# A change to a kernel

A Trainium2 kernel in raw Bass. Each change is traced through the code before it is run; then its result is given, and at the end why.

## The inputs

From the reference program:

~~~python
kernel_name = 'mk_gnn_resnorm_d2_gnn_r8_3d297f'
~~~

The reference program's inputs, by name, type and shape:

~~~text
x: float32 [6250, 256]
src: int32 [100000]
dst: int32 [100000]
L0_gnn_Wq: float32 [256, 256]
L0_gnn_Wk: float32 [256, 256]
L0_gnn_Wv: float32 [256, 256]
L0_gnn_ln_g: float32 [256]
L0_gnn_ln_b: float32 [256]
L0_gnn_W1: float32 [256, 1024]
L0_gnn_b1: float32 [1024]
L0_gnn_prelu_alpha: float32 [1024]
L0_gnn_W2: float32 [1024, 256]
L0_gnn_b2: float32 [256]
L1_gnn_W: float32 [256, 256]
L1_gnn_b: float32 [256]
~~~

## The kernel

This version passes the check below. Parts that the changes do not touch are left out, as marked.

~~~python
from contextlib import ExitStack
import concourse.bass as bass
from concourse import mybir
ALU = mybir.AluOpType
ACT = mybir.ActivationFunctionType
AX = mybir.AxisListType
F32 = mybir.dt.float32
BF16 = mybir.dt.bfloat16
I32 = mybir.dt.int32
P = 128
N_NODES, F, HEADS = 6250, 256, 8
DH = F // HEADS
N_EDGES = 100000
HID = 4 * F
HC = HID // P
FC = F // P
BIG = 1.0e30
EPS = 1e-5
WINS = -(-N_NODES // P)
WINS_PAD = WINS + 1
NODES_PAD = WINS_PAD * P
NO_NODE = WINS * P
TILES = -(-N_EDGES // P)
TROWS = 112
TPR = -(-TILES // TROWS)
TILES_PAD = TROWS * TPR
CHUNKS = 16
GS = 4
RING = 4
LAP = GS * RING
SLOTS = -(-(TILES + WINS - 1) // (CHUNKS * GS)) * CHUNKS * GS
SLOTS_TAB = -(-SLOTS // P) * P
SC = SLOTS_TAB // P
LAPS = SLOTS // LAP
PER_CHUNK = SLOTS // CHUNKS
CPOS = PER_CHUNK * P
AW = F + HEADS + 1
assert SLOTS % LAP == 0 and SLOTS_TAB >= SLOTS + LAP and TILES_PAD >= TILES
def wait(eng, sem, value):
    if not isinstance(value, int) or value > 0:
        eng.wait_ge(sem, value)
# ... lines 42 to 46 left out
class Shared:
    def __init__(self, nc, life):
        self.nc, self.life = nc, life
    def sb(self, name, shape, dt, life):
        return life.enter_context(self.nc.sbuf_tensor(name, shape, dt))
    def ps(self, name, shape, dt, life):
        return life.enter_context(self.nc.psum_tensor(name, shape, dt))
    def sem(self, name):
        return self.life.enter_context(self.nc.semaphore(name))
def build(nc, x, xT, edges, wqkv, ln_g, ln_b, w1, b1, alpha, w2, b2, wT, bl, out):
    with ExitStack() as top:
# ... lines 58 to 60 left out
        e.k_rows = nc.dram_tensor("k_rows", (NODES_PAD, F), F32).ap()
        e.v_rows = nc.dram_tensor("v_rows", (NODES_PAD, F), F32).ap()
        e.x1_rows = nc.dram_tensor("x1_rows", (WINS * P, F), F32).ap()
        e.key_rows = nc.dram_tensor("key_rows", (SLOTS_TAB, P), F32).ap()
# ... lines 65 to 71 left out
        e.ident_f = e.sb("ident_f", [P, P], F32, top)
        e.ident_b = e.sb("ident_b", [P, P], BF16, top)
        e.eps_col = e.sb("eps_col", [P, 1], F32, top)
# ... lines 75 to 84 left out
        e.cnt_rec = e.sb("cnt_rec", [P, WINS], F32, top)
# ... lines 86 to 90 left out
        e.agg = e.sb("agg", [P, WINS_PAD * F], F32, top)
# ... lines 92 to 130 left out
        def _(sp):
            sp.dma_start(ed[:], e.edges.rearrange("(p t) c -> p t c", p=TROWS)).then_inc(ed_in, 16)
            sp.wait_ge(tab_d, 20)
            sp.dma_start(e.key_rows.rearrange("(c p) r -> p c r", p=P), key[:]).then_inc(key_out, 16)
            sp.wait_ge(key_out, 16)
# ... lines 136 to 173 left out
            def step(ins):
                done[0] += 1
                ins.then_inc(tab_d, 1)
                dve.wait_ge(tab_d, done[0])
# ... lines 178 to 250 left out
QB = 5
QLAPS = WINS_PAD // (2 * QB)
Q_SCALE = float(F) ** -0.5
def project(nc, e):
    assert WINS_PAD % (2 * QB) == 0 and Q_SCALE == 2.0 ** -4
    with ExitStack() as ctx:
# ... lines 257 to 276 left out
        def _(sp):
            def load(i, b):
                wait(sp, projected, (2 * i + b - 1) * QB)
                sp.dma_start(xt[:, b], xT_v[:, :, bass.ds((2 * i + b) * (QB * P), QB * P)]).then_inc(xt_in[b], 16)
            def store(i, b):
                sp.wait_ge(kv_copied, (2 * i + b + 1) * QB)
                sp.dma_start(k_v[:, bass.ds((2 * i + b) * QB, QB), :], kv_sb[:, b, :, 0:F]).then_inc(kv_stored[b], 16)
                sp.dma_start(v_v[:, bass.ds((2 * i + b) * QB, QB), :], kv_sb[:, b, :, F:2 * F]).then_inc(kv_stored[b], 16)
            def lap(i, last):
                for b in range(2):
                    store(i, b)
                    if not last:
                        load(i + 1, b)
            sp.dma_start(w_sb[:], e.wqkv.rearrange("(c p) n -> p c n", p=P)).then_inc(w_in, 16)
            load(0, 0)
            load(0, 1)
            laps(sp, lap, QLAPS)
            for b in range(2):
                sp.wait_ge(kv_stored[b], 32 * QLAPS)
        @block.tensor
        def _(pe):
            def lap(i, last):
                for b in range(2):
                    pe.wait_ge(xt_in[b], 16 * (i + 1))
                    for m in range(QB):
                        done = (2 * i + b) * QB + m
                        par = (b * QB + m) % 2
                        wait(pe, kv_copied, done - 1)
                        wait(pe, q_lo, done - 1)
                        for c in range(FC):
                            pe.matmul(ps_kv[:, par, :], xt[:, b, c, m * P:(m + 1) * P], w_sb[:, c, 0:2 * F],
                                      start=(c == 0), stop=(c == FC - 1))
                        for c in range(FC):
                            mm = pe.matmul(ps_q[:, par, 0:F], xt[:, b, c, m * P:(m + 1) * P], w_sb[:, c, 2 * F:],
                                           start=(c == 0), stop=(c == FC - 1))
                        mm.then_inc(projected, 1)
            pe.wait_ge(w_in, 16)
            laps(pe, lap, QLAPS)
        @block.scalar
        def _(act):
            def lap(i, last):
                for b in range(2):
                    wait(act, kv_stored[b], 32 * i)
                    for m in range(QB):
                        done = (2 * i + b) * QB + m
                        par = (b * QB + m) % 2
                        act.wait_ge(projected, done + 1)
                        act.activation(kv_sb[:, b, m, :], ps_kv[:, par, :], ACT.Copy).then_inc(kv_copied, 1)
                        act.activation(e.q_parts[:, bass.ds(done * (3 * F), F)], ps_q[:, par, 0:F], ACT.Copy,
                                       scale=Q_SCALE).then_inc(q_hi, 1)
            laps(act, lap, QLAPS)
        @block.vector
        def _(dve):
            def lap(i, last):
                for t in range(2 * QB):
                    done = 2 * QB * i + t
                    par = t % 2
                    at = done * (3 * F)
                    dve.wait_ge(q_hi, done + 1)
                    dve.scalar_tensor_tensor(q_rest[:, par], ps_q[:, par, 0:F], Q_SCALE,
                                             e.q_parts[:, bass.ds(at, F)], ALU.mult, ALU.subtract).then_inc(q_less_hi, 1)
                    dve.wait_ge(q_less_hi, done + 1)
                    dve.tensor_scalar(e.q_parts[:, bass.ds(at + F, F)], q_rest[:, par], 1.0, None,
                                      ALU.mult).then_inc(q_mid, 1)
                    dve.wait_ge(q_mid, done + 1)
                    dve.tensor_tensor(e.q_parts[:, bass.ds(at + 2 * F, F)], q_rest[:, par],
                                      e.q_parts[:, bass.ds(at + F, F)], ALU.subtract).then_inc(q_lo, 1)
            laps(dve, lap, QLAPS)
def edge_scores(nc, e):
    with ExitStack() as ctx:
# ... lines 347 to 363 left out
        def _(pool):
            def lap(i, last):
                for g in range(RING):
                    n = i * RING + g
                    pool.wait_ge(staged, n + 1)
                    wait(pool, multiplied, n - RING + 1)
                    pool.sem_inc(pool_turns, 1)
                    for j in range(GS):
                        pool.indirect_dma_start(out=k_buf[:, g, j, :], out_offset=None, in_=e.k_rows[:, :],
                                                in_offset=bass.IndirectOffsetOnAxis(ap=e.stage[:, g, j:j + 1], axis=0)
                                                ).then_inc(rows_in[g], 16)
            laps(pool, lap, LAPS)
        @block.scalar
        def _(act):
            def stage_group(i, g):
                act.activation(e.stage[:, g, :], e.src_idx[:, bass.ds(i * LAP + g * GS, GS)],
                               ACT.Copy).then_inc(staged, 1)
            def lap(i, last):
                for g in range(RING):
                    n = i * RING + g
                    act.wait_ge(hot_turned, n + 1)
                    wait(act, q_picked, n - 1)
                    act.activation(hot_t[:, g % 2], ps_hot[:, g % 2, 0:GS, :], ACT.Copy).then_inc(hot_t_copied, 1)
                    if g == 0:
                        wait(act, rows_in[RING - 1], 16 * GS * i)
                        stage_group(i, RING - 1)
                    elif not last:
                        act.wait_ge(rows_in[g - 1], 16 * GS * (i + 1))
                        stage_group(i + 1, g - 1)
            for g in range(RING - 1):
                stage_group(0, g)
            laps(act, lap, LAPS)
        @block.vector
        def _(dve):
            def make_hot(i, g):
                wait(dve, hot_turned, i * RING + g - RING + 1)
                for j in range(GS):
                    ins = dve.tensor_scalar(hot[:, g, j, :], e.iota_b[:],
                                            e.dst_loc[:, bass.ds(i * LAP + g * GS + j, 1)], None, ALU.is_equal)
                ins.then_inc(hot_made, 1)
            def lap(i, last):
                for g in range(RING):
                    n = i * RING + g
                    dve.wait_ge(rows_in[g], 16 * GS * (i + 1))
                    dve.wait_ge(q_picked, n + 1)
                    dve.tensor_tensor(prod[:, g % 2], k_buf[:, g], ps_q[:, g % 2], ALU.mult).then_inc(multiplied, 1)
                    if g < 2:
                        make_hot(i, g + 2)
                    elif not last:
                        make_hot(i + 1, g - 2)
                    dve.wait_ge(multiplied, n + 1)
                    dve.tensor_reduce(e.score[:, bass.ds(n * (GS * HEADS), GS * HEADS)],
                                      prod[:, g % 2].rearrange("p j (h d) -> p (j h) d", d=DH),
                                      AX.X, ALU.add).then_inc(scored, 1)
            make_hot(0, 0)
            make_hot(0, 1)
            laps(dve, lap, LAPS)
        @block.tensor
        def _(pe):
            win_regs = [pe.alloc_register(f"pick_at{j}") for j in range(GS)]
            def turn(i, g):
                n = i * RING + g
                pe.wait_ge(hot_made, n + 1)
                wait(pe, hot_t_copied, n - 1)
                for j in range(GS):
                    mm = pe.transpose(ps_hot[:, g % 2, j, :], hot[:, g, j, :], e.ident_b[:])
                mm.then_inc(hot_turned, 1)
            def lap(i, last):
                for g in range(RING):
                    n = i * RING + g
                    if g < RING - 1:
                        turn(i, g + 1)
                    elif not last:
                        turn(i + 1, 0)
                    pe.reg_load(win_regs, e.q_at[0:1, bass.ds(n * GS, GS)])
                    pe.wait_ge(hot_t_copied, n + 1)
                    wait(pe, multiplied, n - 1)
                    for j in range(GS):
                        at = pe.snap(win_regs[j], min_val=0, max_val=(WINS_PAD - 1) * 3 * F)
                        for part in range(3):
                            mm = pe.matmul(ps_q[:, g % 2, j, :], hot_t[:, g % 2, j, :],
                                           e.q_parts[:, bass.ds(at + part * F, F)],
                                           start=(part == 0), stop=(part == 2))
                    mm.then_inc(q_picked, 1)
            turn(0, 0)
            laps(pe, lap, LAPS)
def edge_softmax(nc, e):
    QUADS = PER_CHUNK // 4
    with ExitStack() as ctx:
        key = e.sb("key_t", [P, CPOS], F32, ctx)
        cut = e.sb("cut", [P, CPOS + 1], F32, ctx)
# ... lines 455 to 478 left out
        def _(sp):
            for h in range(HEADS):
                sp.dma_start(key[h * CHUNKS:(h + 1) * CHUNKS, :],
                             e.key_rows[0:SLOTS, :].rearrange("(c s) r -> c (s r)", c=CHUNKS)).then_inc(key_in, 16)
        @block.gpsimd
        def _(pool):
            for n in range(QUADS):
                pool.tensor_copy(packed[:, 4 * n:4 * n + 4], score_v[:, 4 * n:4 * n + 4]).then_inc(s_packed, 1)
        @block.tensor
        def _(pe):
            for n in range(QUADS):
                pe.wait_ge(s_packed, n + 1)
                if n >= 4:
                    pe.wait_ge(s_copied, n - 3)
                for j in range(4):
                    mm = pe.transpose(ps_t[:, n % 4, j, :], packed[:, 4 * n + j].rearrange("p h c -> p (h c)"),
                                      e.ident_f[:])
                mm.then_inc(s_turned, 1)
            pe.wait_ge(spread_made, 1)
            pe.matmul(ps_c[:, 0:4 * CHUNKS], e.head_eq[:], spread[:].rearrange("p a c -> p (a c)"),
                      start=True, stop=True).then_inc(spread_done, 1)
            pe.wait_ge(m_made, 1)
            pe.wait_ge(s_copied, QUADS)
            for n in range(QUADS):
                if n >= 4:
                    pe.wait_ge(m_taken, n - 3)
                for j in range(4):
                    mm = pe.transpose(ps_t[:, n % 4, j, :], score_t[:, (4 * n + j) * P:(4 * n + j + 1) * P],
                                      e.ident_f[:])
                mm.then_inc(m_turned, 1)
        @block.scalar
        def _(act):
            for n in range(QUADS):
                act.wait_ge(s_turned, n + 1)
                act.activation(score_t[:, 4 * n * P:4 * (n + 1) * P], ps_t[:, n % 4].rearrange("p j r -> p (j r)"),
                               ACT.Copy).then_inc(s_copied, 1)
            act.wait_ge(m_taken, QUADS)
            act.activation(e.score[:], e.score[:], ACT.Exp).then_inc(exp_done, 1)
        @block.vector
        def _(dve):
            done = [0]
            def step(ins):
                done[0] += 1
                ins.then_inc(chunk_d, 1)
                dve.wait_ge(chunk_d, done[0])
            dve.wait_ge(key_in, 16 * HEADS)
# ... lines 525 to 536 left out
            dve.tensor_tensor(spread[:], ends[:].unsqueeze(2).to_broadcast([P, 4, CHUNKS]),
                              e.chunk_sel[:].unsqueeze(1).to_broadcast([P, 4, CHUNKS]), ALU.mult).then_inc(spread_made, 1)
            dve.wait_ge(spread_done, 1)
            step(dve.tensor_copy(allc[:].rearrange("p a c -> p (a c)"), ps_c[:, 0:4 * CHUNKS]))
# ... lines 541 to 547 left out
            dve.tensor_tensor_scan(score_t[:, ::-1], cut[:, CPOS:0:-1], run[:, ::-1], edge_max[:, 1:2],
                                   ALU.add, ALU.max).then_inc(m_made, 1)
            for n in range(QUADS):
                dve.wait_ge(m_turned, n + 1)
                sv = score_v[:, 4 * n:4 * n + 4]
                dve.tensor_tensor(sv, sv, ps_t[:, n % 4].rearrange("p j (h c) -> p j h c", c=CHUNKS),
                                  ALU.subtract).then_inc(m_taken, 1)
def segment_sums(nc, e, what, rows, sums, width, sums_at):
    msg = what == "msg"
    with ExitStack() as ctx:
# ... lines 558 to 572 left out
        def _(pool):
            def lap(i, last):
                for g in range(RING):
                    n = i * RING + g
                    pool.wait_ge(staged, n + 1)
                    if msg:
                        wait(pool, weighed_made, n - RING + 1)
                    else:
                        wait(pool, summed, GS * (n - RING + 1))
                    pool.sem_inc(pool_turns, 1)
                    for j in range(GS):
                        pool.indirect_dma_start(out=r_buf[:, g, j, :], out_offset=None, in_=rows[:, :],
                                                in_offset=bass.IndirectOffsetOnAxis(ap=e.stage[:, g, j:j + 1], axis=0)
                                                ).then_inc(rows_in[g], 16)
            laps(pool, lap, LAPS)
        @block.scalar
        def _(act):
            def stage_group(i, g):
                act.activation(e.stage[:, g, :], e.src_idx[:, bass.ds(i * LAP + g * GS, GS)],
                               ACT.Copy).then_inc(staged, 1)
            def lap(i, last):
                for g in range(RING):
                    n = i * RING + g
                    if g == 0:
                        wait(act, rows_in[RING - 1], 16 * GS * i)
                        stage_group(i, RING - 1)
                    elif not last:
                        act.wait_ge(rows_in[g - 1], 16 * GS * (i + 1))
                        stage_group(i + 1, g - 1)
                    if msg:
                        wait(act, summed, GS * (n - 1))
                        act.activation(weighed[:, g % 2, :, F:F + HEADS],
                                       e.score[:, bass.ds(n * (GS * HEADS), GS * HEADS)].rearrange(
                                           "p (j h) -> p j h", h=HEADS), ACT.Copy).then_inc(exps_put, 1)
            for g in range(RING - 1):
                stage_group(0, g)
            laps(act, lap, LAPS)
        @block.vector
        def _(dve):
            at_regs = [dve.alloc_register(f"{what}_at{j}") for j in range(GS)]
            def make_hot(i, g, j):
                if j == 0:
                    wait(dve, summed, GS * (i * RING + g - 1))
                ins = dve.tensor_scalar(hot[:, g % 2, j, :], e.iota_f[:],
                                        e.dst_loc[:, bass.ds(i * LAP + g * GS + j, 1)], None, ALU.is_equal)
                ins.then_inc(hot_made, 1)
            def weigh(i, g):
                n = i * RING + g
                dve.wait_ge(rows_in[g], 16 * GS * (i + 1))
                wait(dve, summed, GS * (n - 1))
                dve.tensor_tensor(
                    weighed[:, g % 2, :, 0:F].rearrange("p j (h d) -> p j h d", d=DH),
                    r_buf[:, g].rearrange("p j (h d) -> p j h d", d=DH),
                    e.score[:, bass.ds(n * (GS * HEADS), GS * HEADS)].rearrange(
                        "p (j h) -> p j h", h=HEADS).unsqueeze(3).to_broadcast([P, GS, HEADS, DH]),
                    ALU.mult).then_inc(weighed_made, 1)
            def add(i, g, j):
                n = i * RING + g
                if j == 0:
                    dve.reg_load(at_regs, sums_at[0:1, bass.ds(n * GS, GS)])
                at = dve.snap(at_regs[j], min_val=0, max_val=(WINS_PAD - 1) * width)
                dve.wait_ge(summed, GS * n + j + 1)
                wait(dve, added, GS * n + j)
                dst = sums[:, bass.ds(at, width)]
                dve.tensor_tensor(dst, dst, ps_sum[:, g % 2, j, 0:width], ALU.add).then_inc(added, 1)
            def lap(i, last):
                for g in range(RING):
                    if msg:
                        weigh(i, g)
                    for j in range(GS):
                        if g < RING - 1:
                            make_hot(i, g + 1, j)
                        elif not last:
                            make_hot(i + 1, 0, j)
                        if g > 0:
                            add(i, g - 1, j)
                        elif not isinstance(i, int) or i > 0:
                            add(i - 1, RING - 1, j)
            dve.memset(sums[:], 0.0).then_inc(cleared, 1)
            if msg:
                dve.memset(weighed[:, :, :, AW - 1:AW], 1.0).then_inc(cleared, 1)
            dve.wait_ge(cleared, 2 if msg else 1)
            for j in range(GS):
                make_hot(0, 0, j)
            laps(dve, lap, LAPS)
            for j in range(GS):
                add(LAPS - 1, RING - 1, j)
        @block.tensor
        def _(pe):
            def lap(i, last):
                for g in range(RING):
                    n = i * RING + g
                    if msg:
                        pe.wait_ge(cleared, 2)
                        pe.wait_ge(exps_put, n + 1)
                        pe.wait_ge(weighed_made, n + 1)
                    else:
                        pe.wait_ge(rows_in[g], 16 * GS * (i + 1))
                    pe.wait_ge(hot_made, GS * (n + 1))
                    wait(pe, added, GS * (n - 1))
                    for j in range(GS):
                        data = weighed[:, g % 2, j, :] if msg else r_buf[:, g, j, :]
                        pe.matmul(ps_sum[:, g % 2, j, 0:width], hot[:, g % 2, j, :], data,
                                  start=True, stop=True).then_inc(summed, 1)
            laps(pe, lap, LAPS)
PAIRS = -(-WINS // 2)
NLAPS = (PAIRS - 1) // 2
assert 2 * NLAPS == PAIRS - 1 and WINS % 2 == 1
def pair_laps(eng, body):
    body(0, 0, 2)
    body(1, 1, 2)
    with eng.Fori(1, NLAPS) as i:
        body(2 * i, 0, 2)
        body(2 * i + 1, 1, 2)
    body(PAIRS - 1, 0, 1)
LN_STEPS = 7
def layer_norm(dve, step, dst, src, mv, stats, nw, settled, var_ready, std_ready, count):
    for w in range(nw):
        step(dve.bn_stats(stats[:, w, :], src[:, w, :]), w == nw - 1)
    dve.sem_inc(settled, 1)
    for w in range(nw):
        step(dve.bn_aggr(mv[:, w, 0:2], stats[:, w, :]), w == nw - 1)
    dve.sem_inc(var_ready, 1)
    dve.wait_ge(std_ready, count)
    step(dve.reciprocal(mv[:, 0:nw, 3:4], mv[:, 0:nw, 2:3]))
    for w in range(nw):
        step(dve.tensor_scalar(dst[:, w, :], src[:, w, :], mv[:, w, 0:1], mv[:, w, 3:4],
                               ALU.subtract, ALU.mult), w == nw - 1)
def root(act, mv, nw, eps_col, var_ready, std_ready, count):
    act.wait_ge(var_ready, count)
    act.activation(mv[:, 0:nw, 2:3], mv[:, 0:nw, 1:2], ACT.Sqrt, bias=eps_col).then_inc(std_ready, 1)
def node_ffn(nc, e):
    with ExitStack() as ctx:
        w1_sb = e.sb("w1_sb", [P, FC, HID], F32, ctx)
        w2_sb = e.sb("w2_sb", [P, HC, F], F32, ctx)
        cols = e.sb("cols", [P, 3, HC], F32, ctx)
        neg = e.sb("neg", [P, 2, HC], F32, ctx)
        rows = e.sb("rows", [P, 3, F], F32, ctx)
        x_in = e.sb("x_in", [P, 2, 2, F], F32, ctx)
        rst = e.sb("rst", [P, 2, 2, F], F32, ctx)
        rst_t = e.sb("rst_t", [P, 2, FC, 2 * P], F32, ctx)
        relu_p = e.sb("relu_p", [P, 4, 2 * P], F32, ctx)
        relu_n = e.sb("relu_n", [P, 4, 2 * P], F32, ctx)
        hid = e.sb("hid", [P, HC, 2 * P], F32, ctx)
        zr = e.sb("zr", [P, 2, HEADS], F32, ctx)
        t0 = e.sb("t0", [P, 2, F], F32, ctx)
        mv = e.sb("mv", [P, 2, 4], F32, ctx)
        stats = e.sb("stats", [P, 2, 6], F32, ctx)
        ps_tr = e.ps("ps_tr", [P, FC, 2 * P], F32, ctx)
        ps_h = e.ps("ps_h", [P, 4, 512], F32, ctx)
        ps_f = e.ps("ps_f", [P, 2, 512], F32, ctx)
        par_in = e.sem("par_in")
        x_ld = [e.sem("x_ld0"), e.sem("x_ld1")]
        vec_d = e.sem("vec_d")
        rst_made = e.sem("rst_made")
        rst_turned = e.sem("rst_turned")
        rst_copied = e.sem("rst_copied")
        hid_mm = e.sem("hid_mm")
        relu_d = e.sem("relu_d")
        hid_made = e.sem("hid_made")
        ffn_mm = e.sem("ffn_mm")
        x1_made = e.sem("x1_made")
        x1_out = e.sem("x1_out")
        neg_made = e.sem("neg_made")
        var_ready = e.sem("var_ready")
        settled = e.sem("settled")
        std_ready = e.sem("std_ready")
        block = ctx.enter_context(nc.Block())
# ... lines 741 to 744 left out
        def _(sp):
            sp.dma_start(w1_sb[:], e.w1.rearrange("(c p) n -> p c n", p=P)).then_inc(par_in, 16)
            sp.dma_start(w2_sb[:], e.w2.rearrange("(c p) n -> p c n", p=P)).then_inc(par_in, 16)
            for k, col in enumerate((e.b1, e.alpha)):
                sp.dma_start(cols[:, k, :], col).then_inc(par_in, 16)
            for k, row in enumerate((e.ln_g, e.ln_b, e.b2)):
                sp.dma_start(rows[:, k, :], row.to_broadcast([P, F])).then_inc(par_in, 16)
            def body(n, par, nw):
                wait(sp, x1_made, n - 1)
                sp.dma_start(x_in[:, par, 0:nw, :], x_v[:, bass.ds(2 * n, nw), :]).then_inc(x_ld[par], 16)
            pair_laps(sp, body)
        @block.gpsimd
        def _(pool):
            def body(n, par, nw):
                pool.wait_ge(x1_made, n + 1)
                pool.dma_start(x1_v[:, bass.ds(2 * n, nw), :], x1_s[:, bass.ds(2 * n, nw), :]).then_inc(x1_out, 16)
            pair_laps(pool, body)
            pool.wait_ge(x1_out, 16 * PAIRS)
        @block.vector
        def _(dve):
            done = [0]
            def pre(n, par, nw, step):
                a = e.acc[:, bass.ds(2 * n * AW, nw * AW)].rearrange("p (w a) -> p w a", a=AW)
                h = t0[:, 0:nw]
                step(dve.tensor_scalar(zr[:, 0:nw], a[:, :, F:F + HEADS], 0.5, None, ALU.max))
                step(dve.reciprocal(zr[:, 0:nw], zr[:, 0:nw]))
                step(dve.tensor_tensor(h.rearrange("p w (h d) -> p w h d", d=DH),
                                       a[:, :, 0:F].rearrange("p w (h d) -> p w h d", d=DH),
                                       zr[:, 0:nw].unsqueeze(3).to_broadcast([P, nw, HEADS, DH]), ALU.mult))
                dve.wait_ge(x_ld[par], 8 * (n - par) + 16)
                step(dve.tensor_tensor(h, h, x_in[:, par, 0:nw], ALU.add))
                layer_norm(dve, step, h, h, mv, stats, nw, settled, var_ready, std_ready, 3 * n + 1)
                step(dve.tensor_tensor(h, h, rows[:, 0:1, :].to_broadcast([P, nw, F]), ALU.mult))
                dve.tensor_tensor(rst[:, par, 0:nw], h, rows[:, 1:2, :].to_broadcast([P, nw, F]),
                                  ALU.add).then_inc(rst_made, 1)
            def prelu(n, par, nw):
                for hc in range(HC):
                    dve.wait_ge(relu_d, HC * n + hc + 1)
                    if hc == 0:
                        wait(dve, ffn_mm, n)
                    dve.scalar_tensor_tensor(hid[:, hc, 0:nw * P], relu_n[:, hc % 4, 0:nw * P], neg[:, 1, hc:hc + 1],
                                             relu_p[:, hc % 4, 0:nw * P], ALU.mult, ALU.add).then_inc(hid_made, 1)
            def post(n, par, nw, step):
                y = t0[:, 0:nw]
                dve.wait_ge(ffn_mm, n + 1)
                step(dve.tensor_tensor(y, ps_f[:, 0:nw, 0:F], rows[:, 2:3, :].to_broadcast([P, nw, F]), ALU.add))
                step(dve.tensor_tensor(y, y, rst[:, par, 0:nw], ALU.add))
                layer_norm(dve, step, y, y, mv, stats, nw, settled, var_ready, std_ready, 3 * n + 2)
                step(dve.tensor_tensor(y, y, rows[:, 0:1, :].to_broadcast([P, nw, F]), ALU.mult))
                step(dve.tensor_tensor(y, y, rows[:, 1:2, :].to_broadcast([P, nw, F]), ALU.add))
                step(dve.tensor_tensor(y, y, x_in[:, par, 0:nw], ALU.add))
                layer_norm(dve, step, x1_s[:, bass.ds(2 * n, nw), :], y, mv, stats, nw,
                           settled, var_ready, std_ready, 3 * n + 3)
                dve.sem_inc(x1_made, 1)
            def counted(base):
                k = [0]
                def step(ins, last=True):
                    k[0] += 1
                    ins.then_inc(vec_d, 1)
                    if last:
                        dve.wait_ge(vec_d, base + k[0])
                return step
            STEPS = (5 + LN_STEPS) + (5 + 2 * LN_STEPS)
            def body(n, par, nw):
                step = counted(1 + n * STEPS)
                pre(n, par, nw, step)
                prelu(n, par, nw)
                post(n, par, nw, step)
            dve.wait_ge(par_in, 16 * 7)
            dve.tensor_scalar(neg[:], cols[:, 0:2, :], -1.0, None, ALU.mult).then_inc(neg_made, 1)
            a = e.acc[:].rearrange("p (w a) -> p w a", a=AW)
            dve.tensor_scalar(e.cnt_rec[:].unsqueeze(2), a[:, 0:WINS, AW - 1:AW], 1.0, None, ALU.max).then_inc(vec_d, 1)
            dve.wait_ge(vec_d, 1)
            dve.reciprocal(e.cnt_rec[:], e.cnt_rec[:]).then_inc(neg_made, 1)
            dve.wait_ge(neg_made, 2)
            pair_laps(dve, body)
        @block.scalar
        def _(act):
            act.wait_ge(neg_made, 1)
            act.wait_ge(par_in, 16 * 7)
            def body(n, par, nw):
                root(act, mv, nw, e.eps_col[:], var_ready, std_ready, 3 * n + 1)
                act.wait_ge(rst_turned, n + 1)
                act.activation(rst_t[:, par, :, 0:nw * P], ps_tr[:, :, 0:nw * P], ACT.Copy).then_inc(rst_copied, 1)
                for hc in range(HC):
                    act.wait_ge(hid_mm, HC * n + hc + 1)
                    wait(act, hid_made, HC * n + hc - 3)
                    act.activation(relu_p[:, hc % 4, 0:nw * P], ps_h[:, hc % 4, 0:nw * P], ACT.Relu,
                                   bias=cols[:, 0, hc:hc + 1])
                    act.activation(relu_n[:, hc % 4, 0:nw * P], ps_h[:, hc % 4, 0:nw * P], ACT.Relu,
                                   bias=neg[:, 0, hc:hc + 1], scale=-1.0).then_inc(relu_d, 1)
                root(act, mv, nw, e.eps_col[:], var_ready, std_ready, 3 * n + 2)
                root(act, mv, nw, e.eps_col[:], var_ready, std_ready, 3 * n + 3)
            pair_laps(act, body)
        @block.tensor
        def _(pe):
            pe.wait_ge(par_in, 16 * 7)
            def body(n, par, nw):
                pe.wait_ge(rst_made, n + 1)
                for w in range(nw):
                    for c in range(FC):
                        mm = pe.transpose(ps_tr[:, c, w * P:(w + 1) * P], rst[:, par, w, c * P:(c + 1) * P],
                                          e.ident_f[:])
                mm.then_inc(rst_turned, 1)
                pe.wait_ge(rst_copied, n + 1)
                for hc in range(HC):
                    wait(pe, relu_d, HC * n + hc - 3)
                    for c in range(FC):
                        mm = pe.matmul(ps_h[:, hc % 4, 0:nw * P], w1_sb[:, c, hc * P:(hc + 1) * P],
                                       rst_t[:, par, c, 0:nw * P], start=(c == 0), stop=(c == FC - 1))
                    mm.then_inc(hid_mm, 1)
                wait(pe, x1_made, n)
                for hc in range(HC):
                    pe.wait_ge(hid_made, HC * n + hc + 1)
                    for w in range(nw):
                        mm = pe.matmul(ps_f[:, w, 0:F], hid[:, hc, w * P:(w + 1) * P], w2_sb[:, hc, :],
                                       start=(hc == 0), stop=(hc == HC - 1))
                mm.then_inc(ffn_mm, 1)
            pair_laps(pe, body)
def node_out(nc, e):
    with ExitStack() as ctx:
        wt_sb = e.sb("wt_sb", [P, FC, F], F32, ctx)
        bl_row = e.sb("bl_row", [P, 1, F], F32, ctx)
        mean = e.sb("mean", [P, 2, F], F32, ctx)
        mean_t = e.sb("mean_t", [P, FC, 2 * P], F32, ctx)
        y = e.sb("y", [P, 2, F], F32, ctx)
        res = e.sb("res", [P, 2, 2, F], F32, ctx)
        mv = e.sb("mv_o", [P, 2, 4], F32, ctx)
        stats = e.sb("stats_o", [P, 2, 6], F32, ctx)
        ps_tr = e.ps("ps_tro", [P, FC, 2 * P], F32, ctx)
        ps_y = e.ps("ps_y", [P, 2, 512], F32, ctx)
        par_in = e.sem("o_par_in")
        vec_d = e.sem("o_vec_d")
        mean_made = e.sem("mean_made")
        mean_turned = e.sem("mean_turned")
        mean_copied = e.sem("mean_copied")
        y_mm = e.sem("y_mm")
        var_ready = e.sem("o_var_ready")
        settled = e.sem("o_settled")
        std_ready = e.sem("o_std_ready")
        res_made = e.sem("res_made")
        res_out = [e.sem("res_out0"), e.sem("res_out1")]
        block = ctx.enter_context(nc.Block())
        x1_s = e.x1_all[:].rearrange("p (w f) -> p w f", f=F)
        full = (WINS - 1) * P
        out_v = e.out[0:full, :].rearrange("(w p) f -> p w f", p=P)
        @block.sync
        def _(sp):
            sp.dma_start(wt_sb[:], e.wT.rearrange("(c p) n -> p c n", p=P)).then_inc(par_in, 16)
            sp.dma_start(bl_row[:, 0, :], e.bl.to_broadcast([P, F])).then_inc(par_in, 16)
            def body(n, par, nw):
                sp.wait_ge(res_made, n + 1)
                if nw == 2:
                    sp.dma_start(out_v[:, bass.ds(2 * n, 2), :], res[:, par]).then_inc(res_out[par], 16)
                else:
                    rest = N_NODES - full
                    sp.dma_start(e.out[full:N_NODES, :], res[0:rest, par, 0, :]).then_inc(res_out[par], 16)
            pair_laps(sp, body)
            sp.wait_ge(res_out[0], 16 * (NLAPS + 1))
            sp.wait_ge(res_out[1], 16 * NLAPS)
        @block.vector
        def _(dve):
            STEPS = 2 + 7
            def body(n, par, nw):
                base = n * STEPS
                k = [0]
                def step(ins, last=True):
                    k[0] += 1
                    ins.then_inc(vec_d, 1)
                    if last:
                        dve.wait_ge(vec_d, base + k[0])
                for w in range(nw):
                    ins = dve.tensor_scalar(mean[:, w, :], e.agg[:, bass.ds((2 * n + w) * F, F)],
                                            e.cnt_rec[:, bass.ds(2 * n + w, 1)], None, ALU.mult)
                ins.then_inc(mean_made, 1)
                dve.wait_ge(y_mm, n + 1)
                step(dve.tensor_tensor(y[:, 0:nw], ps_y[:, 0:nw, 0:F], bl_row[:].to_broadcast([P, nw, F]), ALU.add))
                step(dve.scalar_tensor_tensor(y[:, 0:nw], y[:, 0:nw], 0.0, x1_s[:, bass.ds(2 * n, nw), :],
                                              ALU.max, ALU.add))
                wait(dve, res_out[par], 8 * (n - par))
                layer_norm(dve, step, res[:, par], y, mv, stats, nw, settled, var_ready, std_ready, n + 1)
                dve.sem_inc(res_made, 1)
            dve.wait_ge(par_in, 32)
            pair_laps(dve, body)
        @block.scalar
        def _(act):
            def body(n, par, nw):
                act.wait_ge(mean_turned, n + 1)
                act.activation(mean_t[:, :, 0:nw * P], ps_tr[:, :, 0:nw * P], ACT.Copy).then_inc(mean_copied, 1)
                root(act, mv, nw, e.eps_col[:], var_ready, std_ready, n + 1)
            pair_laps(act, body)
        @block.tensor
        def _(pe):
            pe.wait_ge(par_in, 32)
            def body(n, par, nw):
                pe.wait_ge(mean_made, n + 1)
                for w in range(nw):
                    for c in range(FC):
                        mm = pe.transpose(ps_tr[:, c, w * P:(w + 1) * P], mean[:, w, c * P:(c + 1) * P], e.ident_f[:])
                mm.then_inc(mean_turned, 1)
                pe.wait_ge(mean_copied, n + 1)
                for w in range(nw):
                    for c in range(FC):
                        mm = pe.matmul(ps_y[:, w, 0:F], mean_t[:, c, w * P:(w + 1) * P], wt_sb[:, c, :],
                                       start=(c == 0), stop=(c == FC - 1))
                mm.then_inc(y_mm, 1)
            pair_laps(pe, body)
_INS = ["x", "xT", "edges", "wqkv", "ln_g", "ln_b", "w1", "b1", "alpha", "w2", "b2", "wT", "bl"]
def kernel(**inputs):
    import numpy as _np
    import concourse.bacc as _bacc
    from concourse.bass_utils import run_bass_kernel_spmd as _run
    g = {k: _np.asarray(v) for k, v in inputs.items()}
# ... lines 958 to 981 left out
    args = [nc.dram_tensor(f"in_{k}", arrays[f"in_{k}"].shape, mybir.dt.from_np(arrays[f"in_{k}"].dtype),
                           kind="ExternalInput").ap() for k in _INS]
    args.append(nc.dram_tensor("out_0", (N_NODES, F), F32, kind="ExternalOutput").ap())
# ... lines 985 to 988 left out
~~~

## The check

Each version is built for the chip and then run in the instruction-level simulator with its race detector on. The run must end, and the outputs must be finite and agree with the reference within bounds. A version can fail by a data race, a semaphore race, a deadlock, NaN or inf, wrong values, a read of memory that it has not written, or a refusal by the build. The simulator fills memory that was never written with NaN and refuses most reads of bytes that still belong to an earlier tile.

## Change 1, to the kernel above

~~~diff
--- before.py
+++ after.py
@@ -679,12 +679,14 @@
 NLAPS = (PAIRS - 1) // 2
 assert 2 * NLAPS == PAIRS - 1 and WINS % 2 == 1
 def pair_laps(eng, body):
-    body(0, 0, 2)
-    body(1, 1, 2)
-    with eng.Fori(1, NLAPS) as i:
-        body(2 * i, 0, 2)
-        body(2 * i + 1, 1, 2)
-    body(PAIRS - 1, 0, 1)
+    body(0, 0, 2, 2)
+    body(1, 1, 2, 2)
+    with eng.Fori(1, NLAPS - 1) as i:
+        body(2 * i, 0, 2, 2)
+        body(2 * i + 1, 1, 2, 2)
+    body(PAIRS - 3, 0, 2, 2)
+    body(PAIRS - 2, 1, 2, 1)
+    body(PAIRS - 1, 0, 1, 0)
 LN_STEPS = 7
 def layer_norm(dve, step, dst, src, mv, stats, nw, settled, var_ready, std_ready, count):
     for w in range(nw):
@@ -711,8 +713,8 @@
         x_in = e.sb("x_in", [P, 2, 2, F], F32, ctx)
         rst = e.sb("rst", [P, 2, 2, F], F32, ctx)
         rst_t = e.sb("rst_t", [P, 2, FC, 2 * P], F32, ctx)
-        relu_p = e.sb("relu_p", [P, 4, 2 * P], F32, ctx)
-        relu_n = e.sb("relu_n", [P, 4, 2 * P], F32, ctx)
+        relu_p = e.sb("relu_p", [P, HC, 2 * P], F32, ctx)
+        relu_n = e.sb("relu_n", [P, HC, 2 * P], F32, ctx)
         hid = e.sb("hid", [P, HC, 2 * P], F32, ctx)
         zr = e.sb("zr", [P, 2, HEADS], F32, ctx)
         t0 = e.sb("t0", [P, 2, F], F32, ctx)
@@ -731,6 +733,7 @@
         relu_d = e.sem("relu_d")
         hid_made = e.sem("hid_made")
         ffn_mm = e.sem("ffn_mm")
+        ffn_read = e.sem("ffn_read")
         x1_made = e.sem("x1_made")
         x1_out = e.sem("x1_out")
         neg_made = e.sem("neg_made")
@@ -749,13 +752,13 @@
                 sp.dma_start(cols[:, k, :], col).then_inc(par_in, 16)
             for k, row in enumerate((e.ln_g, e.ln_b, e.b2)):
                 sp.dma_start(rows[:, k, :], row.to_broadcast([P, F])).then_inc(par_in, 16)
-            def body(n, par, nw):
+            def body(n, par, nw, nxt):
                 wait(sp, x1_made, n - 1)
                 sp.dma_start(x_in[:, par, 0:nw, :], x_v[:, bass.ds(2 * n, nw), :]).then_inc(x_ld[par], 16)
             pair_laps(sp, body)
         @block.gpsimd
         def _(pool):
-            def body(n, par, nw):
+            def body(n, par, nw, nxt):
                 pool.wait_ge(x1_made, n + 1)
                 pool.dma_start(x1_v[:, bass.ds(2 * n, nw), :], x1_s[:, bass.ds(2 * n, nw), :]).then_inc(x1_out, 16)
             pair_laps(pool, body)
@@ -764,6 +767,7 @@
         def _(dve):
             done = [0]
             def pre(n, par, nw, step):
+                root_no = 3 * n - 1 if not isinstance(n, int) or n > 0 else 1
                 a = e.acc[:, bass.ds(2 * n * AW, nw * AW)].rearrange("p (w a) -> p w a", a=AW)
                 h = t0[:, 0:nw]
                 step(dve.tensor_scalar(zr[:, 0:nw], a[:, :, F:F + HEADS], 0.5, None, ALU.max))
@@ -773,28 +777,30 @@
                                        zr[:, 0:nw].unsqueeze(3).to_broadcast([P, nw, HEADS, DH]), ALU.mult))
                 dve.wait_ge(x_ld[par], 8 * (n - par) + 16)
                 step(dve.tensor_tensor(h, h, x_in[:, par, 0:nw], ALU.add))
-                layer_norm(dve, step, h, h, mv, stats, nw, settled, var_ready, std_ready, 3 * n + 1)
+                layer_norm(dve, step, h, h, mv, stats, nw, settled, var_ready, std_ready, root_no)
                 step(dve.tensor_tensor(h, h, rows[:, 0:1, :].to_broadcast([P, nw, F]), ALU.mult))
-                dve.tensor_tensor(rst[:, par, 0:nw], h, rows[:, 1:2, :].to_broadcast([P, nw, F]),
-                                  ALU.add).then_inc(rst_made, 1)
-            def prelu(n, par, nw):
+                step(dve.tensor_tensor(rst[:, par, 0:nw], h, rows[:, 1:2, :].to_broadcast([P, nw, F]), ALU.add))
+                dve.sem_inc(rst_made, 1)
+            def prelu(n, nw):
+                wait(dve, ffn_mm, n)
                 for hc in range(HC):
                     dve.wait_ge(relu_d, HC * n + hc + 1)
-                    if hc == 0:
-                        wait(dve, ffn_mm, n)
-                    dve.scalar_tensor_tensor(hid[:, hc, 0:nw * P], relu_n[:, hc % 4, 0:nw * P], neg[:, 1, hc:hc + 1],
-                                             relu_p[:, hc % 4, 0:nw * P], ALU.mult, ALU.add).then_inc(hid_made, 1)
+                    dve.scalar_tensor_tensor(hid[:, hc, 0:nw * P], relu_n[:, hc, 0:nw * P], neg[:, 1, hc:hc + 1],
+                                             relu_p[:, hc, 0:nw * P], ALU.mult, ALU.add).then_inc(hid_made, 1)
             def post(n, par, nw, step):
                 y = t0[:, 0:nw]
                 dve.wait_ge(ffn_mm, n + 1)
-                step(dve.tensor_tensor(y, ps_f[:, 0:nw, 0:F], rows[:, 2:3, :].to_broadcast([P, nw, F]), ALU.add))
+                dve.tensor_tensor(y, ps_f[:, 0:nw, 0:F], rows[:, 2:3, :].to_broadcast([P, nw, F]),
+                                  ALU.add).then_inc(ffn_read, 1)
+                dve.wait_ge(ffn_read, n + 1)
                 step(dve.tensor_tensor(y, y, rst[:, par, 0:nw], ALU.add))
-                layer_norm(dve, step, y, y, mv, stats, nw, settled, var_ready, std_ready, 3 * n + 2)
+                first = 3 * n + 3 if nw == 2 else 3 * n + 2
+                layer_norm(dve, step, y, y, mv, stats, nw, settled, var_ready, std_ready, first)
                 step(dve.tensor_tensor(y, y, rows[:, 0:1, :].to_broadcast([P, nw, F]), ALU.mult))
                 step(dve.tensor_tensor(y, y, rows[:, 1:2, :].to_broadcast([P, nw, F]), ALU.add))
                 step(dve.tensor_tensor(y, y, x_in[:, par, 0:nw], ALU.add))
                 layer_norm(dve, step, x1_s[:, bass.ds(2 * n, nw), :], y, mv, stats, nw,
-                           settled, var_ready, std_ready, 3 * n + 3)
+                           settled, var_ready, std_ready, first + 1)
                 dve.sem_inc(x1_made, 1)
             def counted(base):
                 k = [0]
@@ -804,12 +810,14 @@
                     if last:
                         dve.wait_ge(vec_d, base + k[0])
                 return step
-            STEPS = (5 + LN_STEPS) + (5 + 2 * LN_STEPS)
-            def body(n, par, nw):
-                step = counted(1 + n * STEPS)
-                pre(n, par, nw, step)
-                prelu(n, par, nw)
-                post(n, par, nw, step)
+            PRE = 6 + LN_STEPS
+            POST = 4 + 2 * LN_STEPS
+            def body(n, par, nw, nxt):
+                if not isinstance(n, int) or n > 0:
+                    post(n - 1, 1 - par, 2, counted(1 + (n + 1) * PRE + (n - 1) * POST))
+                prelu(n, nw)
+                if nxt:
+                    pre(n + 1, 1 - par, nxt, counted(1 + (n + 1) * PRE + n * POST))
             dve.wait_ge(par_in, 16 * 7)
             dve.tensor_scalar(neg[:], cols[:, 0:2, :], -1.0, None, ALU.mult).then_inc(neg_made, 1)
             a = e.acc[:].rearrange("p (w a) -> p w a", a=AW)
@@ -817,35 +825,55 @@
             dve.wait_ge(vec_d, 1)
             dve.reciprocal(e.cnt_rec[:], e.cnt_rec[:]).then_inc(neg_made, 1)
             dve.wait_ge(neg_made, 2)
+            pre(0, 0, 2, counted(1))
             pair_laps(dve, body)
+            post(PAIRS - 1, 0, 1, counted(1 + PAIRS * PRE - 2 - 1 + (PAIRS - 1) * POST))
         @block.scalar
         def _(act):
             act.wait_ge(neg_made, 1)
             act.wait_ge(par_in, 16 * 7)
-            def body(n, par, nw):
-                root(act, mv, nw, e.eps_col[:], var_ready, std_ready, 3 * n + 1)
+            def relus(n, nw, chunks):
+                for hc in chunks:
+                    act.wait_ge(hid_mm, HC * n + hc + 1)
+                    if hc == 0:
+                        wait(act, hid_made, HC * n)
+                    act.activation(relu_p[:, hc, 0:nw * P], ps_h[:, hc % 4, 0:nw * P], ACT.Relu,
+                                   bias=cols[:, 0, hc:hc + 1])
+                    act.activation(relu_n[:, hc, 0:nw * P], ps_h[:, hc % 4, 0:nw * P], ACT.Relu,
+                                   bias=neg[:, 0, hc:hc + 1], scale=-1.0).then_inc(relu_d, 1)
+            def copy_turned(n, par, nw):
                 act.wait_ge(rst_turned, n + 1)
                 act.activation(rst_t[:, par, :, 0:nw * P], ps_tr[:, :, 0:nw * P], ACT.Copy).then_inc(rst_copied, 1)
-                for hc in range(HC):
-                    act.wait_ge(hid_mm, HC * n + hc + 1)
-                    wait(act, hid_made, HC * n + hc - 3)
-                    act.activation(relu_p[:, hc % 4, 0:nw * P], ps_h[:, hc % 4, 0:nw * P], ACT.Relu,
-                                   bias=cols[:, 0, hc:hc + 1])
-                    act.activation(relu_n[:, hc % 4, 0:nw * P], ps_h[:, hc % 4, 0:nw * P], ACT.Relu,
-                                   bias=neg[:, 0, hc:hc + 1], scale=-1.0).then_inc(relu_d, 1)
-                root(act, mv, nw, e.eps_col[:], var_ready, std_ready, 3 * n + 2)
-                root(act, mv, nw, e.eps_col[:], var_ready, std_ready, 3 * n + 3)
+            def take_root(nw, count):
+                root(act, mv, nw, e.eps_col[:], var_ready, std_ready, count)
+            def body(n, par, nw, nxt):
+                later = not isinstance(n, int) or n > 0
+                relus(n, nw, range(0, 3))
+                if later:
+                    take_root(2, 3 * n)
+                relus(n, nw, range(3, 6))
+                if later:
+                    take_root(2, 3 * n + 1)
+                relus(n, nw, range(6, HC))
+                if nxt:
+                    take_root(nxt, 3 * n + 2)
+                    copy_turned(n + 1, 1 - par, nxt)
+            take_root(2, 1)
+            copy_turned(0, 0, 2)
             pair_laps(act, body)
+            take_root(1, 3 * PAIRS - 1)
+            take_root(1, 3 * PAIRS)
         @block.tensor
         def _(pe):
             pe.wait_ge(par_in, 16 * 7)
-            def body(n, par, nw):
+            def turn(n, par, nw):
                 pe.wait_ge(rst_made, n + 1)
                 for w in range(nw):
                     for c in range(FC):
                         mm = pe.transpose(ps_tr[:, c, w * P:(w + 1) * P], rst[:, par, w, c * P:(c + 1) * P],
                                           e.ident_f[:])
                 mm.then_inc(rst_turned, 1)
+            def body(n, par, nw, nxt):
                 pe.wait_ge(rst_copied, n + 1)
                 for hc in range(HC):
                     wait(pe, relu_d, HC * n + hc - 3)
@@ -853,32 +881,36 @@
                         mm = pe.matmul(ps_h[:, hc % 4, 0:nw * P], w1_sb[:, c, hc * P:(hc + 1) * P],
                                        rst_t[:, par, c, 0:nw * P], start=(c == 0), stop=(c == FC - 1))
                     mm.then_inc(hid_mm, 1)
-                wait(pe, x1_made, n)
+                wait(pe, ffn_read, n)
                 for hc in range(HC):
                     pe.wait_ge(hid_made, HC * n + hc + 1)
                     for w in range(nw):
                         mm = pe.matmul(ps_f[:, w, 0:F], hid[:, hc, w * P:(w + 1) * P], w2_sb[:, hc, :],
                                        start=(hc == 0), stop=(hc == HC - 1))
                 mm.then_inc(ffn_mm, 1)
+                if nxt:
+                    turn(n + 1, 1 - par, nxt)
+            turn(0, 0, 2)
             pair_laps(pe, body)
 def node_out(nc, e):
     with ExitStack() as ctx:
         wt_sb = e.sb("wt_sb", [P, FC, F], F32, ctx)
         bl_row = e.sb("bl_row", [P, 1, F], F32, ctx)
-        mean = e.sb("mean", [P, 2, F], F32, ctx)
-        mean_t = e.sb("mean_t", [P, FC, 2 * P], F32, ctx)
+        mean = e.sb("mean", [P, 2, 2, F], F32, ctx)
+        mean_t = e.sb("mean_t", [P, 2, FC, 2 * P], F32, ctx)
         y = e.sb("y", [P, 2, F], F32, ctx)
         res = e.sb("res", [P, 2, 2, F], F32, ctx)
         mv = e.sb("mv_o", [P, 2, 4], F32, ctx)
         stats = e.sb("stats_o", [P, 2, 6], F32, ctx)
-        ps_tr = e.ps("ps_tro", [P, FC, 2 * P], F32, ctx)
-        ps_y = e.ps("ps_y", [P, 2, 512], F32, ctx)
+        ps_tr = e.ps("ps_tro", [P, 2, FC, 2 * P], F32, ctx)
+        ps_y = e.ps("ps_y", [P, 2, 2, 512], F32, ctx)
         par_in = e.sem("o_par_in")
         vec_d = e.sem("o_vec_d")
         mean_made = e.sem("mean_made")
         mean_turned = e.sem("mean_turned")
         mean_copied = e.sem("mean_copied")
         y_mm = e.sem("y_mm")
+        y_read = e.sem("y_read")
         var_ready = e.sem("o_var_ready")
         settled = e.sem("o_settled")
         std_ready = e.sem("o_std_ready")
@@ -892,7 +924,7 @@
         def _(sp):
             sp.dma_start(wt_sb[:], e.wT.rearrange("(c p) n -> p c n", p=P)).then_inc(par_in, 16)
             sp.dma_start(bl_row[:, 0, :], e.bl.to_broadcast([P, F])).then_inc(par_in, 16)
-            def body(n, par, nw):
+            def body(n, par, nw, nxt):
                 sp.wait_ge(res_made, n + 1)
                 if nw == 2:
                     sp.dma_start(out_v[:, bass.ds(2 * n, 2), :], res[:, par]).then_inc(res_out[par], 16)
@@ -904,50 +936,69 @@
             sp.wait_ge(res_out[1], 16 * NLAPS)
         @block.vector
         def _(dve):
-            STEPS = 2 + 7
-            def body(n, par, nw):
-                base = n * STEPS
+            STEPS = 1 + LN_STEPS
+            def take_mean(n, par, nw):
+                wait(dve, mean_turned, n - 1)
+                for w in range(nw):
+                    ins = dve.tensor_scalar(mean[:, par, w, :], e.agg[:, bass.ds((2 * n + w) * F, F)],
+                                            e.cnt_rec[:, bass.ds(2 * n + w, 1)], None, ALU.mult)
+                ins.then_inc(mean_made, 1)
+            def body(n, par, nw, nxt):
                 k = [0]
                 def step(ins, last=True):
                     k[0] += 1
                     ins.then_inc(vec_d, 1)
                     if last:
-                        dve.wait_ge(vec_d, base + k[0])
-                for w in range(nw):
-                    ins = dve.tensor_scalar(mean[:, w, :], e.agg[:, bass.ds((2 * n + w) * F, F)],
-                                            e.cnt_rec[:, bass.ds(2 * n + w, 1)], None, ALU.mult)
-                ins.then_inc(mean_made, 1)
+                        dve.wait_ge(vec_d, n * STEPS + k[0])
+                if nxt:
+                    take_mean(n + 1, 1 - par, nxt)
                 dve.wait_ge(y_mm, n + 1)
-                step(dve.tensor_tensor(y[:, 0:nw], ps_y[:, 0:nw, 0:F], bl_row[:].to_broadcast([P, nw, F]), ALU.add))
+                dve.tensor_tensor(y[:, 0:nw], ps_y[:, par, 0:nw, 0:F], bl_row[:].to_broadcast([P, nw, F]),
+                                  ALU.add).then_inc(y_read, 1)
+                dve.wait_ge(y_read, n + 1)
                 step(dve.scalar_tensor_tensor(y[:, 0:nw], y[:, 0:nw], 0.0, x1_s[:, bass.ds(2 * n, nw), :],
                                               ALU.max, ALU.add))
                 wait(dve, res_out[par], 8 * (n - par))
                 layer_norm(dve, step, res[:, par], y, mv, stats, nw, settled, var_ready, std_ready, n + 1)
                 dve.sem_inc(res_made, 1)
             dve.wait_ge(par_in, 32)
+            take_mean(0, 0, 2)
             pair_laps(dve, body)
         @block.scalar
         def _(act):
-            def body(n, par, nw):
+            def copy_turned(n, par, nw):
                 act.wait_ge(mean_turned, n + 1)
-                act.activation(mean_t[:, :, 0:nw * P], ps_tr[:, :, 0:nw * P], ACT.Copy).then_inc(mean_copied, 1)
+                wait(act, y_mm, n - 1)
+                act.activation(mean_t[:, par, :, 0:nw * P], ps_tr[:, par, :, 0:nw * P],
+                               ACT.Copy).then_inc(mean_copied, 1)
+            def body(n, par, nw, nxt):
+                if nxt:
+                    copy_turned(n + 1, 1 - par, nxt)
                 root(act, mv, nw, e.eps_col[:], var_ready, std_ready, n + 1)
+            copy_turned(0, 0, 2)
             pair_laps(act, body)
         @block.tensor
         def _(pe):
             pe.wait_ge(par_in, 32)
-            def body(n, par, nw):
+            def turn(n, par, nw):
                 pe.wait_ge(mean_made, n + 1)
+                wait(pe, mean_copied, n - 1)
                 for w in range(nw):
                     for c in range(FC):
-                        mm = pe.transpose(ps_tr[:, c, w * P:(w + 1) * P], mean[:, w, c * P:(c + 1) * P], e.ident_f[:])
+                        mm = pe.transpose(ps_tr[:, par, c, w * P:(w + 1) * P], mean[:, par, w, c * P:(c + 1) * P],
+                                          e.ident_f[:])
                 mm.then_inc(mean_turned, 1)
+            def body(n, par, nw, nxt):
+                if nxt:
+                    turn(n + 1, 1 - par, nxt)
                 pe.wait_ge(mean_copied, n + 1)
+                wait(pe, y_read, n - 1)
                 for w in range(nw):
                     for c in range(FC):
-                        mm = pe.matmul(ps_y[:, w, 0:F], mean_t[:, c, w * P:(w + 1) * P], wt_sb[:, c, :],
+                        mm = pe.matmul(ps_y[:, par, w, 0:F], mean_t[:, par, c, w * P:(w + 1) * P], wt_sb[:, c, :],
                                        start=(c == 0), stop=(c == FC - 1))
                 mm.then_inc(y_mm, 1)
+            turn(0, 0, 2)
             pair_laps(pe, body)
 _INS = ["x", "xT", "edges", "wqkv", "ln_g", "ln_b", "w1", "b1", "alpha", "w2", "b2", "wT", "bl"]
 def kernel(**inputs):
~~~

### Trace

**Step 1. Inventory of the hunks.**
- `pair_laps`: bodies gain `nxt`; the loop is `Fori(1, NLAPS - 1)`, with n = 22, 23, 24 peeled.
- `node_ffn` buffers: `relu_p`, `relu_n` grow from 4 to HC chunks; new semaphore `ffn_read`.
- SP and GpSimd bodies: signature only.
- DVE `pre`: `root_no`; the `rst` write becomes a counted step, then `sem_inc(rst_made)`.
- DVE `prelu`, `post`: chunk index `hc`; the `ps_f` read now increments `ffn_read`; root counts change.
- DVE body: `post(n-1)`, `prelu(n)`, `pre(n+1)`, with `PRE`, `POST` bases on `vec_d`; `pre(0)` ahead and `post(24)` behind.
- ACT: relus split into 0-2, 3-5, 6-7, with roots between; the `rst_t` copy moves one pair ahead.
- PE: `turn` moved one pair ahead; `ps_f` is guarded by `ffn_read`.
- `node_out`: `mean`, `mean_t`, `ps_tro`, `ps_y` doubled; `y_read` added; mean, turn and copy run one pair ahead.

**Step 2. Trip coverage.** WINS = ceil(6250/128) = 49, PAIRS = 25, NLAPS = 12. The old loop covered n = 2..23 with i = 1..11. The new one has i = 1..10, so n = 2..21, then 22, 23, 24. `body(PAIRS - 2, 1, 2, 1)` hands nw = 1 to pair 24, and `body(24, 0, 1, 0)` starts nothing further. Every pair occurs once with the right parity.

**Step 3. Do the root counts agree?** `pre(0)` uses 1, as does `take_root(2, 1)`. `pre(1)` uses 3·1-1 = 2; ACT body 0 ends with 3·0+2 = 2. In body 5, `post(4)` uses 15 and 16, and ACT takes 3·5 = 15 and 16; `pre(6)` uses 17, ACT 3·5+2 = 17. `post(24)` has `first = 3 * n + 2` = 74, then 75; ACT closes with 3·25-1 = 74 and 75. All widths agree too.

**Step 4. Can the rotated engines wait on each other in a middle body, n = 5?** PE needs `rst_copied` 6, which ACT body 4 gives after PE's `turn(5)`; `turn(5)` needs `rst_made` 6 from `pre(5)` in DVE body 4. PE's first-layer matmuls need `relu_d` up to 44; ACT relus 0-2 need only `hid_mm` and `hid_made` 40, met by `prelu(4)`. DVE `post(4)` needs `ffn_mm` 5, issued at the end of PE body 4, and roots 15 and 16 sit between relu groups that do not need `prelu(5)`. `ps_h` chunks 4..7 need `relu_d` 41..44; these come as ACT advances. `prelu(5)` then supplies `hid_made`, and `ffn_read` 5 was given by `post(4)`. No cycle in these waits.

**Step 5. Are the reused FFN buffers ordered?** `relu_p` chunk writes for n start after `wait(act, hid_made, HC * n)`, so `prelu(n-1)` is over. `hid` is overwritten after `wait(dve, ffn_mm, n)`. `ps_f` is overwritten after `wait(pe, ffn_read, n)`, an increment attached to the reading instruction. `rst[par]` for n+1 replaces n-1: `post(n-1)` read it through a waited step, and its transposes precede `ffn_mm` n on PE, where the Trainium skill says matmuls complete in program order. `rst_t` for n+1 is written after ACT has seen all `hid_mm` of n, later than n-1's reads. `ps_tr` is rewritten after `pe.wait_ge(rst_copied, n + 1)`. `x_in` for n+1 loads only after `x1_made` n, so `post(n-1)` has read the old half. `t0` alternates between `pre` and `post` through waited steps on one engine.

**Step 6. Space.** The two relu buffers add 2·4·256·4 = 8192 bytes per partition. The allocations of `acc` and `x1_all` and the lifetimes of several top buffers are in left-out lines of `build`, so the total cannot be formed. `node_out` PSUM is `ps_tro` 2 banks and `ps_y` 4, within 8.

**Step 7. Do the `vec_d` bases count every step?** For nw = 2 `layer_norm` does 2 + 2 + 1 + 2 = 7 steps. `pre` has 4 before and 2 after: 13 = PRE. `post` has 1 + 7 + 3 + 7 = 18 = POST; its `ps_f` read counts on `ffn_read`. One increment precedes, from `cnt_rec`. `pre(0)` runs 1 to 14; body 0 gives `pre(1)` base 1 + 13 = 14. Body 1: `post(0)` base 1 + 2·13 + 0 = 27, and 14 + 13 = 27. `pre(2)` base 1 + 26 + 18 = 45, and 27 + 18 = 45. The regular trips agree.

**Step 8. And the narrow last pair?** For nw = 1 `layer_norm` does 1 + 1 + 1 + 1 = 4 steps, so `pre(24)` makes 10 increments, three short of PRE. Body 23 runs it with base 1 + 24·13 + 23·18 = 727, which is exact, and leaves `vec_d` = 737. Body 24 then begins with `post(n - 1, 1 - par, 2, counted(1 + (n + 1) * PRE + (n - 1) * POST))`: base 1 + 25·13 + 23·18 = 740. The real value is 737.

The first counted step of `post(23)`, the add of `rst`, raises it to 738, and `dve.wait_ge(vec_d, base + k[0])` asks for 741. Does anything else raise `vec_d`? Only `step` and the one `cnt_rec` instruction increment it, all on DVE, and DVE is the engine now blocked. The final `post(24)` subtracts `- 2 - 1`, but that line comes later; body 24's own base lacks the correction.

**Step 9. What follows the blocked wait?** `ffn_read` 24 has been given, but `x1_made` stays at 23, so GpSimd waits for 24. `prelu(24)` never runs, so PE waits for `hid_made` 193. ACT, after relus 0-2 of pair 24, waits for `var_ready` 72 in `take_root(2, 72)`. No engine can release DVE.

**Step 10. `node_out`, briefly.** Its steps are 1 + 7 = 8 per pair; the short pair is last, so no later base depends on it. `mean` reuse waits `mean_turned` n-1, `mean_t` waits `y_mm` n-1, `ps_tro` waits `mean_copied` n-1, `ps_y` waits `y_read` n-1. All are ordered, though this phase is not reached.

**Step 11. Weighing.** Steps 3 to 5 find no earlier race or cycle. The 8 KiB growth remains a small unknown of the build. The three missing counts of step 8 are met on every schedule: a hang in pair 24's body of `node_ffn` is forecast.

Verdict before the run: it deadlocks (chance of passing: 3 in 100).

### Result

The version deadlocked.

~~~text
DeadlockException: Deadlock detected!
simulate(): machine quiescent with 27 timeline(s) still parked — deadlock:
  core 0 I-4541: parked on SemWait { wait: SyncWait { sync_type: semaphore, id: 164, ant_name: Some("x1_made"), wait_mode: sem_ge_imm, wait_value: Some(24), wait_reg: None }, receive_overhead_ns: 8 }
  core 0 I-5295: parked on SemWait { wait: SyncWait { sync_type: semaphore, id: 155, ant_name: Some("vec_d"), wait_mode: sem_ge_imm, wait_value: Some(741), wait_reg: None }, receive_overhead_ns: 7 }
  core 0 I-5656: parked on SemWait { wait: SyncWait { sync_type: semaphore, id: 167, ant_name: Some("var_ready"), wait_mode: sem_ge_imm, wait_value: Some(72), wait_reg: None }, receive_overhead_ns: 8 }
[cut]
~~~

## Trying a fix

Step 8 found it. The vec_d line parked at 741 is the first counted step of post(23) in body 24: base 740 plus 1, while the real count is 738. The parked lines x1_made 24 and var_ready 72 are the followers of step 9.

~~~diff
--- before.py
+++ after.py
@@ -815,5 +815,5 @@
             def body(n, par, nw, nxt):
                 if not isinstance(n, int) or n > 0:
-                    post(n - 1, 1 - par, 2, counted(1 + (n + 1) * PRE + (n - 1) * POST))
+                    post(n - 1, 1 - par, 2, counted(1 + (n + 1) * PRE + (n - 1) * POST - 3 * (2 - nw)))
                 prelu(n, nw)
                 if nxt:
~~~

Only body 24 has nw = 1, so its base becomes 737 and all other bases stay. post(23) ends at 755, the base that the final post(24) already uses: 1 + 325 - 3 + 432. Roots 72 to 75 then pair up. The patch adds no buffer or semaphore. The remaining risk is node_out, which the failed run never reached; its buffer waits and its 8 steps per pair recount correctly. Chance of passing: 93 in 100.

The patched version passed the check.

The pass confirms that body 24's base was the fault on the simulated path, and that the phase `node_out` completes too; the patched version was not run on a chip. It cures: each wait again asks for its own instruction's increment, and no overlap or part of the change is given up. `pre(24)` could instead raise `vec_d` by the missing 3, with the `- 2 - 1` of the last `post` then dropped.

## Why change 1 failed

The deciding rule is that a wait for at least a count can pass only if that count is reached; it comes from the code and the message. The Trainium skill's page on debugging hangs lists unsatisfiable semaphore waits as a cause of hangs, so a chip would hang too (not run). Before the change the narrow pair's `pre` and `post` came last under one base, so no later base depended on its shorter part.

The trace in hindsight. Step 8 decided it, and step 9 names the DVE, GpSimd and ACT followers correctly, but one clause of step 9 is false: "so PE waits for `hid_made` 193". ACT's relus 0-2 bring `relu_d` only to 195, and PE's first-layer chunk 7 waits for 8·24 + 7 - 3 = 196, so PE parks there before it reaches that wait. The outcome is unchanged.

Step 6 left the space total open because of left-out lines in `build`; the run shows that the program was built. The same buffers stand in the patched version, whose pass supports the orderings closed in steps 3 to 5 and 10 in the simulator.

To carry over. When a software-pipelined rewrite computes semaphore wait values from a fixed step count per trip, recount every trip that makes fewer steps, such as a narrow last one. Then either correct every base that is used after its shorter part, including that of a full-width stage now issued behind it, or make up the missing increments.
